# Two attention branches, one of them masked, with low-rank projections, residual and layer normalisation

A Trainium2 kernel in raw Bass, and a series of changes to it. Each change is traced through the code, then its result is given.

The kernel walks 16 pairs of batches, with the first and last step unrolled and the middle 14 in a `Fori` on every engine but sync, whose loop is partly not shown. For each pair the tensor engine forms projections, the scores that the maxima are taken from, the scores for the exponentials and weighted values in the PSUM banks SN, ST, PR and PV. The scalar engine takes exponentials and high parts, the vector engine takes maxima, low parts and normalisation, gpsimd spreads low parts and adds the residual, and the sync queue moves data. A prologue adds low-rank products from low_sb to the weights. Counting semaphores alone order the engines: in the pair loop a producer adds a fixed number per pair, and its consumer waits for a multiple of the pair index plus an offset; the prologue's waits are constants.

## The inputs

The reference program's inputs, by name, type and shape:

~~~text
x: float32 [32, 64, 512]
ctx_4096: float32 [32, 64, 512]
mask_Bx1x4096_ff1: float32 [32, 1, 512]
L0_xattn_Wq: float32 [512, 512]
L0_xattn_Aq: float32 [512, 16]
L0_xattn_Bq: float32 [16, 512]
L0_xattn_Wk: float32 [512, 128]
L0_xattn_Ak: float32 [512, 16]
L0_xattn_Bk: float32 [16, 128]
L0_xattn_Wv: float32 [512, 128]
L0_xattn_Av: float32 [512, 16]
L0_xattn_Bv: float32 [16, 128]
L0_xattn_Wo: float32 [512, 512]
L0_xattn_Ao: float32 [512, 16]
L0_xattn_Bo: float32 [16, 512]
L1_xattn_W_in: float32 [192, 64]
L1_xattn_b_in: float32 [192]
L1_xattn_W_out: float32 [64, 64]
L1_xattn_b_out: float32 [64]
~~~

## The kernel

This version passes the check below. Parts that the changes do not touch are left out, as marked.

~~~python
from contextlib import ExitStack
import concourse.bass as bass
from concourse import mybir
F32 = mybir.dt.float32
F32R = mybir.dt.float32r
BF16 = mybir.dt.bfloat16
ACT = mybir.ActivationFunctionType
ALU = mybir.AluOpType
AX_X = mybir.AxisListType.X
N, S, H = 32, 64, 512
PAIRS = N // 2
P = 128
KT = H // P
NKV, REP, HD = 8, 4, 16
R = 16
CH, NC, NH1, HD1 = 64, 8, 8, 8
QD = 32
SCALE0 = HD ** -0.5
SCALE1 = HD1 ** -0.5
LORA = 2.0
EPS = 1e-5
PARTS = 3
MROWS = 32 * PARTS
UNITS1, UNITS0 = NC, 4
UNITS = UNITS1 + UNITS0
RING = 4
LOWS = 16
LOW = LOWS * P + 2 * P + 2 * H
CONSTS = 24 + QD + S
SROWS = 3 * QD
def low_factors(t, n):
    a = t[:, n * P:(n + 1) * P]
    right = LOWS * P
    if n < 2 * KT:
        return a, t[:, right + (n % 2) * P:right + (n % 2 + 1) * P], P
    right += 2 * P + (0 if n < 3 * KT else H)
    return a, t[:, right:right + H], H
def build(nc, xT, xn, cT, cn, mask, wq, wkv, wo, low, w1, consts, folds, fold1, ones1, b1v, w1bias, out):
    with ExitStack() as ctx:
        def sb(name, shape, dt=F32):
            return ctx.enter_context(nc.sbuf_tensor(name, shape, dt))
        def ps(name, dt=F32):
            return ctx.enter_context(nc.psum_tensor(name, [P, H], dt))
        def sem(name):
            return ctx.enter_context(nc.semaphore(name))
        masked_dram = nc.dram_tensor("masked_rows", (PAIRS, 2 * NC, 2, 2 * CH), BF16, kind="Internal").ap()
        k0_dram = nc.dram_tensor("k0_parts", (2, P, 2 * S), F32, kind="Internal").ap()
        q0_dram = nc.dram_tensor("q0_parts", (2, P, REP * 2 * S), F32, kind="Internal").ap()
# ... lines 49 to 125 left out
        SN = [ps("sn0"), ps("sn1")]
        ST = [ps("st0"), ps("st1")]
        PR = [ps("pr0"), ps("pr1")]
        PV = [ps("pv0"), ps("pv1")]
# ... lines 130 to 199 left out
        BANK_MM = dict(start=True, stop=True)
        block = ctx.enter_context(nc.Block())
        def after(eng, signal, count):
            if not isinstance(count, int) or count > 0:
                eng.wait_ge(signal, count)
        @block.sync
        def _(sp):
            def load_x(j):
                sp.dma_start(xT_sb[:], xT[bass.ds(j * P, P)]).then_inc(ld_x, 16)
            def load_c(j):
                sp.dma_start(cT_sb[:], cT[bass.ds(j * P, P)]).then_inc(ld_c, 16)
            def load_cn(j):
                sp.dma_start(cn_sb[:], cn[bass.ds(j * P, P), :]).then_inc(ld_cn, 16)
            def load_rows(j):
                sp.dma_start(xn_sb[:], xn[bass.ds(j * P, P), :]).then_inc(ld_xn, 16)
                for n in range(2):
                    sp.dma_start(mk_sb[n * S:(n + 1) * S, :],
                                 mask[bass.ds(j * 2 + n, 1), :].to_broadcast([S, H])).then_inc(ld_mk, 16)
            def part_out(dram, m, part, ready, j, stored):
                sp.wait_ge(ready, j + 1)
                sp.dma_start(dram[m], part).then_inc(stored, 16)
            def stack(dst, dram, order, stored, j, done):
                sp.wait_ge(stored, j * 32 + 32)
                for k, m in enumerate(order):
                    sp.dma_start(dst[k * QD:(k + 1) * QD],
                                 dram[m].rearrange("(a p) n -> p a n", a=4)).then_inc(done, 16)
            def spread_qk1(j):
                after(sp, po_m1, j * 8)
                for m, (own, other, dst) in enumerate(((q1h, q1l, qs1), (k1l, k1h, ks1))):
                    sp.wait_ge(ac_qk1h, j * 2 + m + 1)
                    sp.wait_ge(dv_qk1l, j * 2 + m + 1)
                    for n in range(2):
                        rows, moved = slice(n * S, (n + 1) * S), slice((1 - n) * S, (2 - n) * S)
                        sp.dma_start(dst[rows, n, :], own[rows, :].bitcast(F32)).then_inc(ld_qk1, 16)
                        sp.dma_start(dst[moved, n, :], other[rows, :].bitcast(F32)).then_inc(ld_qk1, 16)
            def load_masked(j):
                sp.dma_start(fold1_sb[MROWS:MROWS + PARTS].rearrange("p a c n h t -> p (a c n h t)"),
                             masked_dram[bass.ds(j, 1)].rearrange("o a n k -> o (a n k)")
                             .to_broadcast([PARTS, 4 * NC * 2 * CH])).then_inc(ld_km, 16)
            load_cn(0)
            sp.dma_start(w1_sb[:], w1).then_inc(ld_first, 16)
            sp.dma_start(consts_sb[:], consts).then_inc(ld_first, 16)
            for n in range(2):
                sp.dma_start(mask_sb[n * PAIRS:(n + 1) * PAIRS],
                             mask.rearrange("(j n) h -> n j h", n=2)[n]).then_inc(ld_mask, 16)
            sp.dma_start(w1bias_sb[:], w1bias).then_inc(ld_bias, 16)
            sp.dma_start(b1v_sb[:], b1v).then_inc(ld_bias, 16)
            load_c(0)
            sp.wait_ge(set_mask, 2)
            for n in range(2):
                sp.dma_start(masked_dram[:, :, n, :], masked_sb[n * PAIRS:(n + 1) * PAIRS]
                             .rearrange("p a c h t -> p (a c) (h t)")).then_inc(st_km, 16)
            spread_qk1(0)
            for hp in range(2):
                for g in range(2):
                    sp.dma_start(fold1_sb[:, hp, g * 4:(g + 1) * 4].rearrange("p c n h t -> p (c n h t)"),
                                 fold1[:, hp]).then_inc(ld_fold, 16)
            for g in range(2):
                sp.dma_start(mT1[:, g, :], folds[:, 16, :]).then_inc(ld_fold, 16)
            sp.wait_ge(st_km, 16 * 2)
            sp.wait_ge(ld_fold, 16 * 7)
            load_masked(0)
            load_x(0)
            sp.wait_ge(pe_v1, 1)
            load_cn(1)
            load_rows(0)
            def step(i, more, more_cn):
                if more:
                    sp.wait_ge(pe_kv0, i + 1)
                    load_c(i + 1)
                after(sp, ld_k0, i * 48)
                part_out(k0_dram, 0, k0h[:].bitcast(F32).rearrange("p b t -> p (b t)"), ac_k0h, i, st_k0)
                part_out(k0_dram, 1, k0l[:].bitcast(F32).rearrange("p b t -> p (b t)"), dv_k0l, i, st_k0)
                after(sp, po_kb0, i * 2)
                stack(ks0[:].rearrange("p a b t -> p a (b t)"), k0_dram, (0, 0, 1), st_k0, i, ld_k0)
                after(sp, ld_q0, i * 48)
                part_out(q0_dram, 0, q0h[:].bitcast(F32).rearrange("p b r q -> p (b r q)"), ac_q0h, i, st_q0)
                part_out(q0_dram, 1, q0l[:].bitcast(F32).rearrange("p b r q -> p (b r q)"), dv_q0l, i, st_q0)
                if more:
                    sp.wait_ge(pe_q0, i + 1)
                    load_x(i + 1)
                stack(qs0[:].bitcast(F32).rearrange("p a b m -> p a (b m)"), q0_dram, (0, 1, 0), st_q0, i, ld_q0)
                if more:
                    spread_qk1(i + 1)
                after(sp, dv_out, i)
                if not isinstance(i, int) or i > 0:
                    sp.dma_start(out[bass.ds((i - 1) * P, P), :], res[:]).then_inc(st_out, 16)
                    load_rows(i)
                if more:
                    sp.wait_ge(pe_st, i * UNITS + UNITS1)
                    load_masked(i + 1)
                if more_cn:
                    sp.wait_ge(pe_v1, i + 2)
                    load_cn(i + 2)
# ... lines 294 to 297 left out
            step(PAIRS - 1, False, False)
            sp.wait_ge(dv_out, PAIRS)
            sp.dma_start(out[(PAIRS - 1) * P:PAIRS * P, :], res[:]).then_inc(st_out, 16)
            sp.wait_ge(st_out, 16 * PAIRS)
        @block.tensor
        def _(pe):
            mm = nc.tensor.matmul
            def project_q1(j):
                pe.wait_ge(ld_cn, j * 16 + 16)
                mm(PR[0][:], w1_sb[:, 0], cn_sb[:], **BANK_MM).then_inc(pe_qk1, 1)
            def project_k1():
                mm(PR[1][:], w1_sb[:, 1], cn_sb[:], **BANK_MM).then_inc(pe_qk1, 1)
            def project_v1(j, a, b):
                if a == 0:
                    after(pe, ac_ex, j * UNITS - 1)
                for c in range(a, b):
                    for dup in range(2):
                        last = mm(ST[0][dup * CH:(dup + 1) * CH, c * S:(c + 1) * S],
                                  cn_sb[:, c * CH:(c + 1) * CH], w1_sb[:, 2, dup * S:(dup + 1) * S], **BANK_MM)
                if b == NC:
                    last.then_inc(pe_v1, 1)
            pe.wait_ge(ld_first, 16 * 2)
            project_q1(0)
            project_k1()
            project_v1(0, 0, NC)
            def low_product(n, bank):
                a, b, w = low_factors(low_sb, n)
                mm(bank[:, 0:w], a, b, **BANK_MM).then_inc(set_bias, 1)
            pe.wait_ge(set_low, 16)
            for n in range(3 * KT):
                if n >= 2:
                    pe.wait_ge(set_w, n - 1)
                low_product(n, SN[n % 2])
            pe.wait_ge(set_w, 3 * KT - 1)
            pe.wait_ge(ld_bias, 16 * 2)
            mm(SN[0][:, 0:1], w1bias_sb[:], b1v_sb[:], **BANK_MM).then_inc(set_bias, 1)
            pe.wait_ge(set_w, 2 * KT)
            pe.wait_ge(ld_fold, 16 * 7)
            def step(i, first, more):
                def maxima1(c):
                    if c < 2:
                        after(pe, ac_w0, i * 2)
                    else:
                        pe.wait_ge(dv_mx, i * UNITS + c - 1)
                    for hp in range(2):
                        o = SN[c % 2][:, hp * 256:(hp + 1) * 256]
                        mm(o, qm1h[:, c, 2 * hp:2 * hp + 2, :].rearrange("p h q -> p (h q)"),
                           kb1h[:, c].rearrange("p a t -> p (a t)"), start=True, stop=False)
                        last = mm(o, negc_sb, fold1_sb[:, 0, c].rearrange("p n h t -> p (n h t)"),
                                  start=False, stop=True)
                    last.then_inc(pe_sn, 1)
                def maxima0(u):
                    b, rp = u // 2, u % 2
                    pe.wait_ge(dv_mx, i * UNITS + UNITS1 + u - 1)
                    mm(SN[u % 2][:], q0h[:, b, 2 * rp:2 * rp + 2, :].rearrange("p r q -> p (r q)"),
                       kb0h[:, b].rearrange("p g t -> p (g t)"), **BANK_MM).then_inc(pe_sn, 1)
                def project_q0(r):
                    for k in range(KT):
                        last = mm(PV[1][:, r * P:(r + 1) * P], wq_sb[:, k, r, :], xT_sb[:, k, :],
                                  start=(k == 0), stop=(k == KT - 1))
                    if r == REP - 1:
                        last.then_inc(pe_q0, 1)
                pe.wait_ge(ld_c, i * 16 + 16)
                after(pe, dv_n1, i * 2 - 1)
                for k in range(KT):
                    mm(PV[0][:, 0:P], wkv_sb[:, k, 0, :], cT_sb[:, k, :], start=(k == 0), stop=(k == KT - 1))
                if first:
                    pe.wait_ge(set_w, 3 * KT + 1)
                pe.wait_ge(ac_m1, i * 16 + 8)
                pe.wait_ge(ld_km, i * 16 + 16)
                maxima1(0)
                for b in range(2):
                    for k in range(KT):
                        for dup in range(2):
                            last = mm(PV[0][dup * S:(dup + 1) * S, P + b * S:P + (b + 1) * S],
                                      cT_sb[:, k, b * S:(b + 1) * S], wkv_sb[:, k, 1, dup * S:(dup + 1) * S],
                                      start=(k == 0), stop=(k == KT - 1))
                last.then_inc(pe_kv0, 1)
                maxima1(1)
                if not first:
                    outputs1(i - 1)
                else:
                    pe.wait_ge(dv_qk1l, 2)
                    for n in range(2):
                        low_product(3 * KT + n, PR[n])
                maxima1(2)
                pe.wait_ge(ld_x, i * 16 + 16)
                after(pe, dv_n1, i * 2)
                project_q0(0)
                maxima1(3)
                project_q0(1)
                pe.wait_ge(ac_m1, i * 16 + 16)
                maxima1(4)
                if first:
                    for n in range(2, 4):
                        pe.wait_ge(set_w, 3 * KT + n)
                        low_product(3 * KT + n, PR[n % 2])
                project_q0(2)
                maxima1(5)
                project_q0(3)
                maxima1(6)
                if first:
                    pe.wait_ge(set_w, LOWS + 1)
                if more:
                    after(pe, dv_y, i)
                    project_q1(i + 1)
                maxima1(7)
                if not first:
                    outputs0(i - 1, 0)
                pe.wait_ge(po_kb0, i * 2 + 1)
                pe.wait_ge(ac_q0h, i + 1)
                maxima0(0)
                maxima0(1)
                pe.wait_ge(dv_p1, i * 5 + 5)
                mt = ST[1][:].bitcast(BF16)
                for g in range(2):
                    nc.tensor.transpose(mt[0:MROWS, g * P:(g + 1) * P], m1p[:, g].rearrange("p a m -> p (a m)"),
                                        ident_sb).then_inc(pe_mt, 1)
                if not first:
                    outputs0(i - 1, 1)
                def scores1(c):
                    if c == 0:
                        pe.wait_ge(po_m1, i * 8 + 8)
                        pe.wait_ge(ac_mt, i * 3 + 2)
                        pe.wait_ge(ac_v1, i * 2 + 2)
                    elif c > 1:
                        pe.wait_ge(ac_ex, i * UNITS + c - 1)
                    for n in range(2):
                        o = ST[c % 2][:, n * 256:(n + 1) * 256]
                        kh = kb1h[:, c, 2 * n:2 * n + 2, :].rearrange("p h t -> p (h t)")
                        kx = kx1[:, c, 2 * n:2 * n + 2, :].rearrange("p h t -> p (h t)")
                        mm(o, kh, qm1h[:, c].rearrange("p h q -> p (h q)"), start=True, stop=False)
                        mm(o, kx, qx1[:, c, n].rearrange("p h q -> p (h q)"), start=False, stop=False)
                        for hp in range(2):
                            last = mm(o[:, hp * P:(hp + 1) * P],
                                      fold1_sb[:, hp, c, n].rearrange("p h t -> p (h t)"),
                                      mT1[:, c // 4, :], start=False, stop=(hp == 1))
                    last.then_inc(pe_st, 1)
                def values1(c):
                    if c == 0:
                        pe.wait_ge(ac_v0, i * 2 + 2)
                        pe.wait_ge(dv_k0l, i + 1)
                        pe.wait_ge(dv_q0l, i + 1)
                    pe.wait_ge(ac_ex, i * UNITS + c + 1)
                    for n in range(2):
                        for h in range(4):
                            last = mm(PV[c // 4][h * QD:(h + 1) * QD,
                                                 (n * 4 + c % 4) * CH:(n * 4 + c % 4 + 1) * CH],
                                      v1b[:, c, n, h, :],
                                      pT[:, c % RING, (n * 4 + h) * CH:(n * 4 + h + 1) * CH], **BANK_MM)
                    last.then_inc(pe_pv, 1)
                for c in range(NC):
                    scores1(c)
                    if c == 0 and more:
                        after(pe, dv_z, i)
                        project_k1()
                    if c < 2:
                        maxima0(2 + c)
                    if c >= 1:
                        values1(c - 1)
                    if c == 4:
                        pe.wait_ge(dv_p0, i * 5 + 5)
                        nc.tensor.transpose(SN[0][:].bitcast(BF16)[0:MROWS, 0:P],
                                            m0p[:].rearrange("p a m -> p (a m)"), ident_sb).then_inc(pe_mt, 1)
                def scores0(u):
# ... lines 463 to 465 left out
                        pe.wait_ge(ld_q0, i * 48 + 48)
                    pe.wait_ge(ac_ex, i * UNITS + UNITS1 + u - 1)
                    b = u // 2
                    for j in range(2):
                        pair = 2 * (u % 2) + j
                        o = ST[u % 2][:, j * 256:(j + 1) * 256]
                        mm(o, kx0[:, pair, b].rearrange("p g t -> p (g t)"), qs0[:, pair, b], start=True,
                           stop=False)
                        for rp in range(2):
                            last = mm(o[:, rp * P:(rp + 1) * P], fold0_sb[:, b, rp, pair, :], mT0[:],
                                      start=False, stop=(rp == 1))
                    last.then_inc(pe_st, 1)
                def values0(u):
                    pe.wait_ge(ac_ex, i * UNITS + UNITS1 + u + 1)
                    b = u // 2
                    for j in range(2):
                        pair = 2 * (u % 2) + j
                        rows = slice(pair * QD, (pair + 1) * QD)
                        pt = pT[:, u % RING, j * 256:(j + 1) * 256]
                        mm(SN[0][rows, b * 256:(b + 1) * 256], v0b[:, b, pair, :], pt, **BANK_MM)
                        last = mm(SN[1][rows, b * 256:(b + 1) * 256], ones0_sb, pt, **BANK_MM)
                    last.then_inc(pe_pv, 1)
                scores0(0)
                values1(NC - 1)
# ... lines 490 to 497 left out
            def outputs1(j):
                pe.wait_ge(dv_n1, j * 2 + 2)
                if not isinstance(j, int) or j < PAIRS - 1:
                    pe.wait_ge(ac_qk1h, j * 2 + 4)
                    pe.wait_ge(dv_qk1l, j * 2 + 4)
                for n in range(2):
                    last = mm(PR[0][n * S:(n + 1) * S, :], w1o_sb, o1n[:, n].rearrange("p g q -> p (g q)"),
                              **BANK_MM)
                last.then_inc(pe_o1, 1)
            def outputs0(j, half):
                if half == 0:
                    pe.wait_ge(ac_o0h, j + 1)
                    pe.wait_ge(po_o0l, j + 1)
                for r in (2 * half, 2 * half + 1):
                    oh = o0h[:, r].rearrange("p b q -> p (b q)")
                    ol = o0l[:, r].rearrange("p b q -> p (b q)")
                    mm(PR[1][:], oh, woh[:, r, :], start=(r == 0), stop=False)
                    mm(PR[1][:], oh, wol[:, r, :], start=False, stop=False)
                    last = mm(PR[1][:], ol, woh[:, r, :], start=False, stop=(r == REP - 1))
                if half == 1:
                    last.then_inc(pe_o0, 1)
            step(0, True, True)
            pe.wait_ge(set_wo, 2)
            with pe.Fori(1, PAIRS - 1) as i:
                step(i, False, True)
            step(PAIRS - 1, False, False)
            outputs1(PAIRS - 1)
            pe.wait_ge(dv_n0, PAIRS)
            for k in range(REP):
                last = mm(PR[1][:], o0[:, k].rearrange("p b q -> p (b q)"), wo_sb[:, k, :], start=(k == 0),
                          stop=(k == REP - 1))
            last.then_inc(pe_o0, 1)
        @block.scalar
        def _(act):
            f = nc.scalar.activation
            act.wait_ge(set_pool, 1)
            act.wait_ge(set_clear, 1)
            act.dma_start(low_sb[0:R, :], low).then_inc(set_low, 16)
            act.dma_start(wkv_sb[:], wkv).then_inc(ld_wkv, 16)
            act.dma_start(wq_sb[:], wq).then_inc(ld_wq, 16)
            act.dma_start(v1b[:], ones1).then_inc(ld_v1b, 16)
            def high_q1(j):
                after(act, ac_m1, j * 16)
                after(act, ld_qk1, j * 128)
                act.wait_ge(pe_qk1, j * 2 + 1)
                f(q1h[:], PR[0][:], ACT.Identity, bias=b1_sb[:, 0:1]).then_inc(ac_qk1h, 1)
            def high_k1(j):
                act.wait_ge(pe_qk1, j * 2 + 2)
                f(k1h[:], PR[1][:], ACT.Identity, bias=b1_sb[:, 1:2]).then_inc(ac_qk1h, 1)
            def mask_high1(j, group, a, b):
                chunks = slice(group * 4, group * 4 + 4)
                for m in range(a, b):
                    src, dst, sel = ((q1h, qm1h, selq_sb), (k1h, kb1h, selk_sb))[m // 4]
                    act.wait_ge(ac_qk1h, j * 2 + 2)
                    f(dst[:, chunks, m % 4, :],
                      src[:].bitcast(F32).rearrange("p (c q) -> p c q", c=NC)[:, chunks], ACT.Copy,
                      scale=sel[:, m % 4:m % 4 + 1]).then_inc(ac_m1, 1)
            def copy_v1(j):
                act.wait_ge(pe_v1, j + 1)
                for dup in range(2):
                    rows = slice(dup * CH, (dup + 1) * CH)
                    f(v1b[rows, :, :, :, dup * HD1:(dup + 1) * HD1].rearrange("p c n h d -> p c (n h) d"),
                      ST[0][rows].rearrange("p (c m d) -> p c m d", c=NC, d=HD1), ACT.Copy).then_inc(ac_v1, 1)
            def high_o0(j):
                act.wait_ge(dv_n0, j + 1)
                f(o0h[:].rearrange("p r b q -> p (r b q)"), o0[:].rearrange("p r b q -> p (r b q)"),
                  ACT.Copy).then_inc(ac_o0h, 1)
            act.wait_ge(ld_first, 16 * 2)
            high_q1(0)
            high_k1(0)
            mask_high1(0, 0, 0, 8)
            mask_high1(0, 1, 0, 8)
            act.wait_ge(ld_v1b, 16)
            copy_v1(0)
            act.dma_start(folds_sb[:], folds).then_inc(ld_fold, 16)
            act.dma_start(wo_sb[:], wo).then_inc(ld_wo, 16)
            def step(i, first, more):
                act.wait_ge(pe_kv0, i + 1)
                after(act, ld_k0, i * 48)
                f(k0h[:].rearrange("p b t -> p (b t)"), PV[0][:, 0:P], ACT.Copy).then_inc(ac_k0h, 1)
                if first:
                    act.wait_ge(set_pool, 2)
                for dup in range(2):
                    rows = slice(dup * S, (dup + 1) * S)
                    f(v0b[rows, :, :, dup * HD:(dup + 1) * HD],
                      PV[0][rows, P:2 * P].rearrange("p (b m d) -> p b m d", b=2, m=4),
                      ACT.Copy).then_inc(ac_v0, 1)
                if not first:
                    high_o0(i - 1)
                act.wait_ge(pe_q0, i + 1)
                after(act, ld_q0, i * 48)
                f(q0h[:].rearrange("p b r q -> p r b q"),
                  PV[1][:].rearrange("p (r b q) -> p r b q", r=REP, b=2), ACT.Copy).then_inc(ac_q0h, 1)
                if more:
                    high_q1(i + 1)
                mt = ST[1][:].bitcast(BF16)
                act.wait_ge(pe_mt, i * 3 + 2)
                for g in range(2):
                    f(mT1[0:MROWS, g, :], mt[0:MROWS, g * P:(g + 1) * P], ACT.Copy).then_inc(ac_mt, 1)
                def exps(u):
                    act.wait_ge(pe_st, i * UNITS + u + 1)
                    if u < RING:
                        after(act, pe_pv, i * UNITS)
                    else:
                        act.wait_ge(pe_pv, i * UNITS + u - RING + 1)
                    f(pT[:, u % RING, :], ST[u % 2][:], ACT.Exp,
                      scale=SCALE1 if u < UNITS1 else SCALE0).then_inc(ac_ex, 1)
                for u in range(UNITS1):
                    exps(u)
                    if more and u == 0:
                        high_k1(i + 1)
                    if more and u >= 4:
                        mask_high1(i + 1, 0, 2 * (u - 4), 2 * (u - 4) + 2)
                    if u == 4:
                        act.wait_ge(pe_mt, i * 3 + 3)
                        f(mT0[:], SN[0][:].bitcast(BF16)[0:MROWS, 0:P], ACT.Copy).then_inc(ac_mt, 1)
                for u in range(UNITS0):
                    exps(UNITS1 + u)
                    if more and u < UNITS0 - 1:
                        mask_high1(i + 1, 1, u, u + 1)
                act.wait_ge(pe_pv, i * UNITS + UNITS)
                after(act, dv_n0, i)
                f(sum0[:], SN[1][:], ACT.Copy).then_inc(ac_w0, 1)
                f(w0[:], SN[0][:], ACT.Copy).then_inc(ac_w0, 1)
                if more:
                    copy_v1(i + 1)
                if more:
                    mask_high1(i + 1, 1, 3, 8)
            step(0, True, True)
            with act.Fori(1, PAIRS - 1) as i:
                step(i, False, True)
            step(PAIRS - 1, False, False)
        @block.gpsimd
        def _(pool):
            g = nc.gpsimd
            g.memset(low_sb[:, 0:LOW // 2], 0.0).then_inc(set_pool, 1)
            g.memset(v0b[:], 0.0).then_inc(set_pool, 1)
            g.memset(minus_half[:], -0.5).then_inc(set_pool, 1)
            def set_out(dst, src, sel, blocks, width, done):
                shape = [src.shape[0], blocks, sel.shape[1], width]
                g.tensor_tensor(dst, src.unsqueeze(2).to_broadcast(shape),
                                sel.unsqueeze(1).unsqueeze(3).to_broadcast(shape), ALU.mult).then_inc(done, 1)
            def set_low1(j, group):
                chunks = slice(group * 4, group * 4 + 4)
                pool.wait_ge(ld_qk1, j * 128 + 128)
                for n in range(2):
                    set_out(qx1[:, chunks, n], qs1[:, n].rearrange("p (c q) -> p c q", c=NC)[:, chunks], selq_sb,
                            4, CH, po_m1)
                for n in range(2):
                    set_out(kx1[:, chunks, 2 * n:2 * n + 2],
                            ks1[:, n].rearrange("p (c t) -> p c t", c=NC)[:, chunks], selh_sb, 4, CH, po_m1)
            pool.wait_ge(ld_first, 16 * 2)
            set_low1(0, 0)
            set_low1(0, 1)
            pool.wait_ge(set_pool, 3)
            def low_o0(j):
                pool.wait_ge(ac_o0h, j + 1)
                g.tensor_tensor(o0l[:], o0[:], o0h[:].bitcast(F32), ALU.subtract).then_inc(po_o0l, 1)
            def residual(j):
                pool.wait_ge(ld_xn, j * 16 + 16)
                pool.wait_ge(dv_y, j + 1)
                g.tensor_tensor(y[:], y1[:], xn_sb[:], ALU.add).then_inc(po_y, 1)
            def deviation(j):
                pool.wait_ge(dv_st, j * 2 + 2)
                g.tensor_tensor(rstd[:], vare[:], minus_half[:], ALU.pow).then_inc(po_rstd, 1)
            def step(i, first, more):
                pool.wait_ge(ac_k0h, i + 1)
                set_out(kb0h[:], k0h[:].bitcast(F32), sel0_sb, 2, S, po_kb0)
                if not first:
                    low_o0(i - 1)
                    residual(i - 1)
                pool.wait_ge(ld_k0, i * 48 + 48)
                set_out(kx0[:].rearrange("p a b g t -> p (a b) g t"), ks0[:].rearrange("p a b t -> p (a b) t"),
                        selg_sb, 8, S, po_kb0)
                if not first:
                    deviation(i - 1)
                if more:
                    for group in range(2):
                        pool.wait_ge(pe_st, i * UNITS + 4 * group + 4)
                        set_low1(i + 1, group)
            step(0, True, True)
            with pool.Fori(1, PAIRS - 1) as i:
                step(i, False, True)
            step(PAIRS - 1, False, False)
            residual(PAIRS - 1)
            deviation(PAIRS - 1)
        @block.vector
        def _(dve):
            v = nc.vector
            v.memset(low_sb[:, LOW // 2:], 0.0).then_inc(set_clear, 1)
            dve.wait_ge(ld_mask, 16 * 2)
            for hp in range(2):
                v.tensor_scalar(masked_sb[:, hp], mask_sb[:].rearrange("p (c t) -> p c t", c=NC).unsqueeze(2)
                                .to_broadcast([N, NC, 2, CH]), 0.0, None, ALU.is_le).then_inc(set_mask, 1)
            def low_qk1(j):
                after(dve, ld_qk1, j * 128)
                for m, (hi, lo) in enumerate(((q1h, q1l), (k1h, k1l))):
                    dve.wait_ge(ac_qk1h, j * 2 + m + 1)
                    v.scalar_tensor_tensor(out=lo[:], in0=PR[m][:], scalar=b1_sb[:, m:m + 1],
                                           in1=hi[:].bitcast(F32), op0=ALU.add,
                                           op1=ALU.subtract).then_inc(dv_qk1l, 1)
            dve.wait_ge(ld_first, 16 * 2)
            low_qk1(0)
            def whole(w, n, bank, loaded):
                dve.wait_ge(loaded, 16)
                dve.wait_ge(set_bias, n + 1 if n < 3 * KT else n + 2)
                v.scalar_tensor_tensor(out=w, in0=bank[:, 0:w.shape[1]], scalar=LORA, in1=w, op0=ALU.mult,
                                       op1=ALU.add).then_inc(set_w, 1)
# ... lines 706 to 709 left out
            dve.wait_ge(set_bias, 3 * KT + 1)
            v.tensor_tensor(b1_sb[:, 3:4], SN[0][:, 0:1], b1_sb[:, 2:3], ALU.add).then_inc(set_w, 1)
            def whole_out(r):
                whole(wo_sb[:, r, :], 3 * KT + r, PR[r % 2], ld_wo)
            def split_out():
                flat = "p r n -> p (r n)"
                dve.wait_ge(set_w, LOWS + 1)
                v.tensor_copy(woh[:].rearrange(flat), wo_sb[:].rearrange(flat)).then_inc(set_wo, 1)
                dve.wait_ge(set_wo, 1)
                v.tensor_tensor(wol[:].rearrange(flat), wo_sb[:].rearrange(flat),
                                woh[:].bitcast(F32).rearrange(flat), ALU.subtract).then_inc(set_wo, 1)
            def alone():
                dve.wait_ge(ld_mask, 16)
            def split3(m, p, r, done, at):
                v.tensor_copy(p[0], m).then_inc(done, 1)
                dve.wait_ge(done, at + 1)
                v.tensor_tensor(r[0], m, p[0], ALU.subtract).then_inc(done, 1)
                dve.wait_ge(done, at + 2)
                v.tensor_copy(p[1], r[0]).then_inc(done, 1)
                dve.wait_ge(done, at + 3)
                v.tensor_tensor(r[1], r[0], p[1], ALU.subtract).then_inc(done, 1)
                dve.wait_ge(done, at + 4)
                v.tensor_copy(p[2], r[1]).then_inc(done, 1)
            def reciprocal0(j, a, b):
                dve.wait_ge(ac_w0, j * 2 + 1)
                for k in range(a, b):
                    v.reciprocal(rec0[:, k * P:(k + 1) * P], sum0[:, k * P:(k + 1) * P]).then_inc(dv_r0, 1)
            def normalise0(j):
                dve.wait_ge(ac_w0, j * 2 + 2)
                dve.wait_ge(dv_r0, j * 4 + 4)
                v.tensor_tensor(o0[:].rearrange("p r b q -> p b r q"),
                                w0[:].rearrange("p (b r q) -> p b r q", b=2, r=REP),
                                rec0[:].rearrange("p (b r q) -> p b r q", b=2, r=REP),
                                ALU.mult).then_inc(dv_n0, 1)
            def masked_y(j):
                dve.wait_ge(pe_o1, j + 1)
                dve.wait_ge(ld_mk, j * 32 + 32)
                v.scalar_tensor_tensor(out=y1[:], in0=PR[0][:], scalar=b1_sb[:, 3:4], in1=mk_sb[:], op0=ALU.add,
                                       op1=ALU.mult).then_inc(dv_y, 1)
            def sum_z(j):
                dve.wait_ge(po_y, j + 1)
                dve.wait_ge(pe_o0, j + 1)
                v.tensor_tensor(z[:], PR[1][:], y[:], ALU.add).then_inc(dv_z, 1)
            def statistics(j):
                dve.wait_ge(dv_z, j + 1)
                v.bn_stats(stats[:], z[:]).then_inc(dv_bn, 1)
                alone()
                dve.wait_ge(dv_bn, j + 1)
                v.bn_aggr(mv[:], stats[:]).then_inc(dv_st, 1)
                dve.wait_ge(dv_st, j * 2 + 1)
                v.tensor_scalar(vare[:], mv[:, 1:2], EPS, None, ALU.add).then_inc(dv_st, 1)
            def normalise(j):
                dve.wait_ge(po_rstd, j + 1)
                after(dve, st_out, j * 16)
                v.tensor_scalar(res[:], z[:], mv[:, 0:1], rstd[:, 0:1], ALU.subtract,
                                ALU.mult).then_inc(dv_out, 1)
            def step(i, first, more):
                for u in range(UNITS1):
                    if u < 4 and not first:
                        reciprocal0(i - 1, u, u + 1)
                    dve.wait_ge(pe_sn, i * UNITS + u + 1)
                    v.tensor_reduce(m1[:, u // 4, (u % 4) * 8:(u % 4) * 8 + 8],
                                    SN[u % 2][:].rearrange("p (m t) -> p m t", t=CH), AX_X,
                                    ALU.max).then_inc(dv_mx, 1)
                    if u in (1, 2, 4, 5) and first:
                        whole_out({1: 0, 2: 1, 4: 2, 5: 3}[u])
                    if u == 3 and not first:
                        normalise0(i - 1)
                    if u == 4 and not first:
                        masked_y(i - 1)
                    if u == 3:
                        dve.wait_ge(ac_v0, i * 2 + 2)
                        after(dve, ld_k0, i * 48)
                        v.tensor_tensor(k0l[:].rearrange("p b t -> p (b t)"), PV[0][:, 0:P],
                                        k0h[:].bitcast(F32).rearrange("p b t -> p (b t)"),
                                        ALU.subtract).then_inc(dv_k0l, 1)
                dve.wait_ge(dv_mx, i * UNITS + UNITS1)
                split3(m1[:], [m1p[:, :, k, :] for k in range(PARTS)], [m1r[:, k] for k in range(2)], dv_p1,
                       i * 5)
                for u in range(UNITS0):
                    dve.wait_ge(pe_sn, i * UNITS + UNITS1 + u + 1)
                    v.tensor_reduce(m0[:, u * NKV:(u + 1) * NKV],
                                    SN[u % 2][:].rearrange("p (m t) -> p m t", t=S), AX_X,
                                    ALU.max).then_inc(dv_mx, 1)
                    if u == 1 and not first:
                        sum_z(i - 1)
                    if u == 1:
                        dve.wait_ge(ac_q0h, i + 1)
                        after(dve, ld_q0, i * 48)
                        v.tensor_tensor(q0l[:].rearrange("p b r q -> p r b q"),
                                        PV[1][:].rearrange("p (r b q) -> p r b q", r=REP, b=2),
                                        q0h[:].bitcast(F32).rearrange("p b r q -> p r b q"),
                                        ALU.subtract).then_inc(dv_q0l, 1)
                    if u == 2 and more:
                        low_qk1(i + 1)
                dve.wait_ge(dv_mx, i * UNITS + UNITS)
                split3(m0[:], [m0p[:, k, :] for k in range(PARTS)], [m0r[:, k] for k in range(2)], dv_p0,
                       i * 5)
                if first:
                    split_out()
                else:
                    statistics(i - 1)
                    normalise(i - 1)
                for k in range(2):
                    alone()
                    dve.wait_ge(pe_pv, i * UNITS + 4 * k + 4)
                    v.stream_shuffle(sum1[:], PV[k][:], [j % 16 + 16 for j in range(32)]).then_inc(dv_s1, 1)
                    dve.wait_ge(dv_s1, i * 2 + k + 1)
                    v.reciprocal(rec1[:], sum1[:]).then_inc(dv_r1, 1)
                    dve.wait_ge(dv_r1, i * 2 + k + 1)
                    v.tensor_tensor(o1n[:, :, k, :], PV[k][:].rearrange("p (n q) -> p n q", n=2),
                                    rec1[:].rearrange("p (n q) -> p n q", n=2), ALU.mult).then_inc(dv_n1, 1)
# ... lines 822 to 831 left out
def lay_out(inp):
    import numpy as np
    def bf16(a):
        return (np.asarray(a, np.float32).view(np.uint32) >> 16).astype(np.uint16)
    x, c = np.asarray(inp["x"]), np.asarray(inp["ctx_4096"])
    def turned(a):
        return np.ascontiguousarray(a.reshape(PAIRS, P, KT, P).transpose(0, 3, 2, 1)).reshape(PAIRS * P, KT, P)
    def by_r(a, axis):
        s = a.shape
        a = a.reshape(s[:axis] + (NKV, REP, HD) + s[axis + 1:])
        return np.swapaxes(a, axis, axis + 1).reshape(s)
    def by_half(a):
        return a.reshape(-1, 4, 2, HD).transpose(0, 2, 1, 3).reshape(-1, P)
# ... lines 845 to 856 left out
    C = 64
# ... lines 858 to 872 left out
    biases = [np.tile(b, 2).reshape(P, 1) for b in (bin_[0:C], bin_[C:2 * C], bout, np.zeros(C, np.float32))]
# ... lines 874 to 910 left out
def kernel(**inputs):
    import concourse.bacc as _bacc
    from concourse.bass_utils import run_bass_kernel_spmd as _run
    nc = _bacc.Bacc("TRN2", target_bir_lowering=False, num_devices=1)
    arrays = lay_out(inputs)
    args = {k: nc.dram_tensor(f"in_{k}", a.shape, mybir.dt.from_np(a.dtype), kind="ExternalInput").ap()
            for k, a in arrays.items()}
    out = nc.dram_tensor("out", (N * S, H), F32, kind="ExternalOutput").ap()
    build(nc, out=out, **args)
    r = _run(nc, [{f"in_{k}": a for k, a in arrays.items()}], core_ids=[0])
    return r.results[0]["out"].reshape(N, S, H)
~~~

## The check

Each version is built for the chip and then run in the instruction-level simulator with its race detector on. The run must end, and the outputs must be finite and agree with the reference within bounds. A version can fail by a data race (a PSUM bank conflict among them), a semaphore race, a deadlock, NaN or inf, wrong values, a read of memory that it has not written, or a refusal by the build. The simulator fills memory that was never written with NaN and refuses most reads of bytes that still belong to an earlier tile.

## Change 1, to the kernel above

~~~diff
--- before.py
+++ after.py
@@ -239,27 +239,35 @@
             load_cn(0)
             sp.dma_start(w1_sb[:], w1).then_inc(ld_first, 16)
             sp.dma_start(consts_sb[:], consts).then_inc(ld_first, 16)
+            sp.wait_ge(set_pool, 1)
+            sp.wait_ge(set_clear, 1)
+            sp.dma_start(low_sb[0:R, :], low).then_inc(set_low, 16)
+            sp.dma_start(wkv_sb[:], wkv).then_inc(ld_wkv, 16)
             for n in range(2):
                 sp.dma_start(mask_sb[n * PAIRS:(n + 1) * PAIRS],
                              mask.rearrange("(j n) h -> n j h", n=2)[n]).then_inc(ld_mask, 16)
+            sp.dma_start(wq_sb[:], wq).then_inc(ld_wq, 16)
+            sp.dma_start(v1b[:], ones1).then_inc(ld_v1b, 16)
             sp.dma_start(w1bias_sb[:], w1bias).then_inc(ld_bias, 16)
             sp.dma_start(b1v_sb[:], b1v).then_inc(ld_bias, 16)
-            load_c(0)
             sp.wait_ge(set_mask, 2)
             for n in range(2):
                 sp.dma_start(masked_dram[:, :, n, :], masked_sb[n * PAIRS:(n + 1) * PAIRS]
                              .rearrange("p a c h t -> p (a c) (h t)")).then_inc(st_km, 16)
-            spread_qk1(0)
+            load_c(0)
             for hp in range(2):
                 for g in range(2):
                     sp.dma_start(fold1_sb[:, hp, g * 4:(g + 1) * 4].rearrange("p c n h t -> p (c n h t)"),
                                  fold1[:, hp]).then_inc(ld_fold, 16)
+            sp.dma_start(folds_sb[:], folds).then_inc(ld_fold, 16)
             for g in range(2):
                 sp.dma_start(mT1[:, g, :], folds[:, 16, :]).then_inc(ld_fold, 16)
             sp.wait_ge(st_km, 16 * 2)
             sp.wait_ge(ld_fold, 16 * 7)
             load_masked(0)
             load_x(0)
+            sp.dma_start(wo_sb[:], wo).then_inc(ld_wo, 16)
+            spread_qk1(0)
             sp.wait_ge(pe_v1, 1)
             load_cn(1)
             load_rows(0)
@@ -417,11 +425,13 @@
                     outputs0(i - 1, 1)
                 def scores1(c):
                     if c == 0:
-                        pe.wait_ge(po_m1, i * 8 + 8)
+                        pe.wait_ge(po_m1, i * 8 + 4)
                         pe.wait_ge(ac_mt, i * 3 + 2)
                         pe.wait_ge(ac_v1, i * 2 + 2)
                     elif c > 1:
                         pe.wait_ge(ac_ex, i * UNITS + c - 1)
+                    if c == 4:
+                        pe.wait_ge(po_m1, i * 8 + 8)
                     for n in range(2):
                         o = ST[c % 2][:, n * 256:(n + 1) * 256]
                         kh = kb1h[:, c, 2 * n:2 * n + 2, :].rearrange("p h t -> p (h t)")
@@ -530,12 +540,6 @@
         @block.scalar
         def _(act):
             f = nc.scalar.activation
-            act.wait_ge(set_pool, 1)
-            act.wait_ge(set_clear, 1)
-            act.dma_start(low_sb[0:R, :], low).then_inc(set_low, 16)
-            act.dma_start(wkv_sb[:], wkv).then_inc(ld_wkv, 16)
-            act.dma_start(wq_sb[:], wq).then_inc(ld_wq, 16)
-            act.dma_start(v1b[:], ones1).then_inc(ld_v1b, 16)
             def high_q1(j):
                 after(act, ac_m1, j * 16)
                 after(act, ld_qk1, j * 128)
@@ -569,8 +573,6 @@
             mask_high1(0, 1, 0, 8)
             act.wait_ge(ld_v1b, 16)
             copy_v1(0)
-            act.dma_start(folds_sb[:], folds).then_inc(ld_fold, 16)
-            act.dma_start(wo_sb[:], wo).then_inc(ld_wo, 16)
             def step(i, first, more):
                 act.wait_ge(pe_kv0, i + 1)
                 after(act, ld_k0, i * 48)
@@ -630,7 +632,7 @@
         @block.gpsimd
         def _(pool):
             g = nc.gpsimd
-            g.memset(low_sb[:, 0:LOW // 2], 0.0).then_inc(set_pool, 1)
+            g.memset(low_sb[:], 0.0).then_inc(set_pool, 1)
             g.memset(v0b[:], 0.0).then_inc(set_pool, 1)
             g.memset(minus_half[:], -0.5).then_inc(set_pool, 1)
             def set_out(dst, src, sel, blocks, width, done):
@@ -663,6 +665,9 @@
             def step(i, first, more):
                 pool.wait_ge(ac_k0h, i + 1)
                 set_out(kb0h[:], k0h[:].bitcast(F32), sel0_sb, 2, S, po_kb0)
+                if first:
+                    set_low1(0, 0)
+                    set_low1(0, 1)
                 if not first:
                     low_o0(i - 1)
                     residual(i - 1)
~~~

The scalar queue's initial loads move to the sync queue, spread_qk1(0) moves later, gpsimd's memset covers all of low_sb, scores1 splits its po_m1 wait, and gpsimd's first step calls set_low1(0, 0) and set_low1(0, 1). Two things are to be checked: whether all writes to low_sb are ordered against each other, and whether po_m1 counts exactly eight set_low1 outputs per pair.

LOW is 16 * 128 + 256 + 1024 = 3328 columns. `g.memset(low_sb[:], 0.0)` writes all of them, and `v.memset(low_sb[:, LOW // 2:], 0.0)` still writes columns 1664 to 3327. Each is the first instruction in its engine's block, with no wait in front. The sync queue waits for set_pool and set_clear before it loads low_sb, so the load follows both memsets, but neither memset waits for the other. Two unordered writes share 1664 columns: a data race. Both write 0.0 and the load comes after, so a chip would hold the same bytes; the check's rule is what breaks.

One set_low1 call makes four set_out calls, each adding 1 to po_m1. The calls before `pool.wait_ge(set_pool, 3)` remain and the first step repeats them, so pair 0 gives 16 instead of 8. Pair 1's waits at 12 and 16 are then met by pair 0, and qx1 and kx1 are rewritten while scores1 may read them. That fault needs ld_qk1 at 128, long after the opening memsets.

Verdict: it fails with a data race.

Result: the version failed with a data race.

~~~text
RaceCondition: Single-core race (core 0)
WRITE(low_sb) without proper synchronization with prior op WRITE(low_sb) which is Pool instruction #5, but this WRITE is only synchronized with Pool instructions through #4.
Prior Instruction I-1783 :  PL Memset out=[dt.float32@low_sb_set:[[3328, 128], [1, 3328]]] mode=Const constant=0  update:S[set_pool]++1
Current Instruction I-1898 : DVE Memset out=[dt.float32@low_sb_set+1664:[[3328, 128], [1, 1664]]] mode=Const constant=0  update:S[set_clear]++1
~~~

## Change 2, to the kernel above

~~~diff
--- before.py
+++ after.py
@@ -239,27 +239,35 @@
             load_cn(0)
             sp.dma_start(w1_sb[:], w1).then_inc(ld_first, 16)
             sp.dma_start(consts_sb[:], consts).then_inc(ld_first, 16)
+            sp.wait_ge(set_pool, 1)
+            sp.wait_ge(set_clear, 1)
+            sp.dma_start(low_sb[0:R, :], low).then_inc(set_low, 16)
+            sp.dma_start(wkv_sb[:], wkv).then_inc(ld_wkv, 16)
             for n in range(2):
                 sp.dma_start(mask_sb[n * PAIRS:(n + 1) * PAIRS],
                              mask.rearrange("(j n) h -> n j h", n=2)[n]).then_inc(ld_mask, 16)
+            sp.dma_start(wq_sb[:], wq).then_inc(ld_wq, 16)
+            sp.dma_start(v1b[:], ones1).then_inc(ld_v1b, 16)
             sp.dma_start(w1bias_sb[:], w1bias).then_inc(ld_bias, 16)
             sp.dma_start(b1v_sb[:], b1v).then_inc(ld_bias, 16)
-            load_c(0)
             sp.wait_ge(set_mask, 2)
             for n in range(2):
                 sp.dma_start(masked_dram[:, :, n, :], masked_sb[n * PAIRS:(n + 1) * PAIRS]
                              .rearrange("p a c h t -> p (a c) (h t)")).then_inc(st_km, 16)
-            spread_qk1(0)
+            load_c(0)
             for hp in range(2):
                 for g in range(2):
                     sp.dma_start(fold1_sb[:, hp, g * 4:(g + 1) * 4].rearrange("p c n h t -> p (c n h t)"),
                                  fold1[:, hp]).then_inc(ld_fold, 16)
+            sp.dma_start(folds_sb[:], folds).then_inc(ld_fold, 16)
             for g in range(2):
                 sp.dma_start(mT1[:, g, :], folds[:, 16, :]).then_inc(ld_fold, 16)
             sp.wait_ge(st_km, 16 * 2)
             sp.wait_ge(ld_fold, 16 * 7)
             load_masked(0)
             load_x(0)
+            sp.dma_start(wo_sb[:], wo).then_inc(ld_wo, 16)
+            spread_qk1(0)
             sp.wait_ge(pe_v1, 1)
             load_cn(1)
             load_rows(0)
@@ -396,12 +404,12 @@
                 maxima1(5)
                 project_q0(3)
                 maxima1(6)
+                maxima1(7)
                 if first:
                     pe.wait_ge(set_w, LOWS + 1)
                 if more:
                     after(pe, dv_y, i)
                     project_q1(i + 1)
-                maxima1(7)
                 if not first:
                     outputs0(i - 1, 0)
                 pe.wait_ge(po_kb0, i * 2 + 1)
@@ -417,11 +425,13 @@
                     outputs0(i - 1, 1)
                 def scores1(c):
                     if c == 0:
-                        pe.wait_ge(po_m1, i * 8 + 8)
+                        pe.wait_ge(po_m1, i * 8 + 4)
                         pe.wait_ge(ac_mt, i * 3 + 2)
                         pe.wait_ge(ac_v1, i * 2 + 2)
                     elif c > 1:
                         pe.wait_ge(ac_ex, i * UNITS + c - 1)
+                    if c == 4:
+                        pe.wait_ge(po_m1, i * 8 + 8)
                     for n in range(2):
                         o = ST[c % 2][:, n * 256:(n + 1) * 256]
                         kh = kb1h[:, c, 2 * n:2 * n + 2, :].rearrange("p h t -> p (h t)")
@@ -448,11 +458,11 @@
                     last.then_inc(pe_pv, 1)
                 for c in range(NC):
                     scores1(c)
+                    if c < 2:
+                        maxima0(2 + c)
                     if c == 0 and more:
                         after(pe, dv_z, i)
                         project_k1()
-                    if c < 2:
-                        maxima0(2 + c)
                     if c >= 1:
                         values1(c - 1)
                     if c == 4:
@@ -530,12 +540,6 @@
         @block.scalar
         def _(act):
             f = nc.scalar.activation
-            act.wait_ge(set_pool, 1)
-            act.wait_ge(set_clear, 1)
-            act.dma_start(low_sb[0:R, :], low).then_inc(set_low, 16)
-            act.dma_start(wkv_sb[:], wkv).then_inc(ld_wkv, 16)
-            act.dma_start(wq_sb[:], wq).then_inc(ld_wq, 16)
-            act.dma_start(v1b[:], ones1).then_inc(ld_v1b, 16)
             def high_q1(j):
                 after(act, ac_m1, j * 16)
                 after(act, ld_qk1, j * 128)
@@ -569,8 +573,6 @@
             mask_high1(0, 1, 0, 8)
             act.wait_ge(ld_v1b, 16)
             copy_v1(0)
-            act.dma_start(folds_sb[:], folds).then_inc(ld_fold, 16)
-            act.dma_start(wo_sb[:], wo).then_inc(ld_wo, 16)
             def step(i, first, more):
                 act.wait_ge(pe_kv0, i + 1)
                 after(act, ld_k0, i * 48)
@@ -607,22 +609,23 @@
                     if more and u == 0:
                         high_k1(i + 1)
                     if more and u >= 4:
-                        mask_high1(i + 1, 0, 2 * (u - 4), 2 * (u - 4) + 2)
+                        mask_high1(i + 1, 0, u - 4, u - 3)
                     if u == 4:
                         act.wait_ge(pe_mt, i * 3 + 3)
                         f(mT0[:], SN[0][:].bitcast(BF16)[0:MROWS, 0:P], ACT.Copy).then_inc(ac_mt, 1)
                 for u in range(UNITS0):
                     exps(UNITS1 + u)
                     if more and u < UNITS0 - 1:
-                        mask_high1(i + 1, 1, u, u + 1)
+                        mask_high1(i + 1, 0, u + 4, u + 5)
                 act.wait_ge(pe_pv, i * UNITS + UNITS)
                 after(act, dv_n0, i)
                 f(sum0[:], SN[1][:], ACT.Copy).then_inc(ac_w0, 1)
                 f(w0[:], SN[0][:], ACT.Copy).then_inc(ac_w0, 1)
                 if more:
+                    mask_high1(i + 1, 0, 7, 8)
                     copy_v1(i + 1)
                 if more:
-                    mask_high1(i + 1, 1, 3, 8)
+                    mask_high1(i + 1, 1, 0, 8)
             step(0, True, True)
             with act.Fori(1, PAIRS - 1) as i:
                 step(i, False, True)
@@ -647,8 +650,6 @@
                     set_out(kx1[:, chunks, 2 * n:2 * n + 2],
                             ks1[:, n].rearrange("p (c t) -> p c t", c=NC)[:, chunks], selh_sb, 4, CH, po_m1)
             pool.wait_ge(ld_first, 16 * 2)
-            set_low1(0, 0)
-            set_low1(0, 1)
             pool.wait_ge(set_pool, 3)
             def low_o0(j):
                 pool.wait_ge(ac_o0h, j + 1)
@@ -663,6 +664,9 @@
             def step(i, first, more):
                 pool.wait_ge(ac_k0h, i + 1)
                 set_out(kb0h[:], k0h[:].bitcast(F32), sel0_sb, 2, S, po_kb0)
+                if first:
+                    set_low1(0, 0)
+                    set_low1(0, 1)
                 if not first:
                     low_o0(i - 1)
                     residual(i - 1)
~~~

Initial loads move to the sync queue, spread_qk1(0) and the first set_low1 calls move later, scores1 splits its po_m1 wait, two tensor-engine pairs swap order, and mask_high1 calls are spread out. Two things are to be checked: whether every sync-queue wait up to spread_qk1(0) can be met, and whether ac_m1 at i * 16 + 8 covers exactly the group 0 slices of qm1h and kb1h.

Before `spread_qk1(0)` the sync queue waits for set_pool and set_clear at 1, raised by the first memsets of gpsimd and vector, which wait for nothing. set_mask at 2 needs ld_mask at 32, from two loads issued above it. st_km at 32 comes from the two stores just issued. ld_fold at 112 comes from seven loads on this queue: four of fold1_sb, one of folds_sb, two of mT1. Inside the call, ac_qk1h and dv_qk1l need project_q1(0) and project_k1, fed by the queue's first three loads. Every wait can be met.

For pair i + 1 the scalar engine issues group 0 slices m = 0 to 3 at u = 4 to 7, m = 4 to 6 in the UNITS0 loop, then m = 7, and only then group 1. Pair 0 also takes group 0 first. The queue is strict FIFO and a pair adds 16, so i * 16 + 8 stands for exactly group 0. These writes start after pe_st reaches i * UNITS + 5, when scores1 has finished reading chunks 0 to 3. gpsimd likewise runs set_low1 for group 0 before group 1, four counts of po_m1 each, so i * 8 + 4 covers chunks 0 to 3 of qx1 and kx1, and scores1(4) waits for the other four. The moved set_low1(0, 0) and set_low1(0, 1) wait for ac_k0h and ld_qk1, and neither needs po_m1.

Verdict: it passes the check.

Result: the version passed the check.

## Change 3, on top of change 2

~~~diff
--- before.py
+++ after.py
@@ -350,9 +350,10 @@
                     for hp in range(2):
                         o = SN[c % 2][:, hp * 256:(hp + 1) * 256]
                         mm(o, qm1h[:, c, 2 * hp:2 * hp + 2, :].rearrange("p h q -> p (h q)"),
-                           kb1h[:, c].rearrange("p a t -> p (a t)"), start=True, stop=False)
-                        last = mm(o, negc_sb, fold1_sb[:, 0, c].rearrange("p n h t -> p (n h t)"),
-                                  start=False, stop=True)
+                           kb1h[:, c].rearrange("p a t -> p (a t)"), start=(hp == 0), stop=False)
+                    for hp in range(2):
+                        last = mm(SN[c % 2][:, hp * 256:(hp + 1) * 256], negc_sb,
+                                  fold1_sb[:, 0, c].rearrange("p n h t -> p (n h t)"), start=False, stop=(hp == 1))
                     last.then_inc(pe_sn, 1)
                 def maxima0(u):
                     b, rp = u // 2, u % 2
@@ -436,12 +437,14 @@
                         o = ST[c % 2][:, n * 256:(n + 1) * 256]
                         kh = kb1h[:, c, 2 * n:2 * n + 2, :].rearrange("p h t -> p (h t)")
                         kx = kx1[:, c, 2 * n:2 * n + 2, :].rearrange("p h t -> p (h t)")
-                        mm(o, kh, qm1h[:, c].rearrange("p h q -> p (h q)"), start=True, stop=False)
+                        mm(o, kh, qm1h[:, c].rearrange("p h q -> p (h q)"), start=(n == 0), stop=False)
                         mm(o, kx, qx1[:, c, n].rearrange("p h q -> p (h q)"), start=False, stop=False)
+                    for n in range(2):
+                        o = ST[c % 2][:, n * 256:(n + 1) * 256]
                         for hp in range(2):
                             last = mm(o[:, hp * P:(hp + 1) * P],
                                       fold1_sb[:, hp, c, n].rearrange("p h t -> p (h t)"),
-                                      mT1[:, c // 4, :], start=False, stop=(hp == 1))
+                                      mT1[:, c // 4, :], start=False, stop=(n == 1 and hp == 1))
                     last.then_inc(pe_st, 1)
                 def values1(c):
                     if c == 0:
~~~

In maxima1 and scores1, only the first half of a bank keeps start=True, and the fold products run after both halves' first products. Two things are to be checked: whether the second half's first matmul in SN or ST finds its written-bits clear, and whether the matmul that increments pe_sn or pe_st is still the last to write its bank.

In maxima1 the hp == 0 product writes columns 0 to 255 of `SN[c % 2]` on 128 partitions with start=True, and the hp == 1 product writes columns 256 to 511 with start=False. The Trainium skill, on "PSUM — Partial Sum Buffer", says a start clears the bits of the whole 2 KiB bank in every quadrant written, while a write sets only its own columns. The tile is 512 fp32 wide, one bank, so the second half finds clear bits and overwrites. In scores1 the n == 0 products touch columns 0 to 255 only, so the n == 1 `kh` product also overwrites, and its `kx` product then adds.

The fold products follow, two in maxima1 and four of 128 columns in scores1, all start=False onto set bits. `last` is rebound by each, so it ends as the final one issued. Matmuls complete in program order, so pe_sn rises after four writes and pe_st after eight. stop=True sits on that same call, closing the group before the bank's next start.

Verdict: it passes the check.

Result: the version passed the check.

## Change 4, on top of change 3

~~~diff
--- before.py
+++ after.py
@@ -437,14 +437,12 @@
                         o = ST[c % 2][:, n * 256:(n + 1) * 256]
                         kh = kb1h[:, c, 2 * n:2 * n + 2, :].rearrange("p h t -> p (h t)")
                         kx = kx1[:, c, 2 * n:2 * n + 2, :].rearrange("p h t -> p (h t)")
-                        mm(o, kh, qm1h[:, c].rearrange("p h q -> p (h q)"), start=(n == 0), stop=False)
+                        mm(o, kh, qm1h[:, c].rearrange("p h q -> p (h q)"), start=True, stop=False)
                         mm(o, kx, qx1[:, c, n].rearrange("p h q -> p (h q)"), start=False, stop=False)
-                    for n in range(2):
-                        o = ST[c % 2][:, n * 256:(n + 1) * 256]
                         for hp in range(2):
                             last = mm(o[:, hp * P:(hp + 1) * P],
                                       fold1_sb[:, hp, c, n].rearrange("p h t -> p (h t)"),
-                                      mT1[:, c // 4, :], start=False, stop=(n == 1 and hp == 1))
+                                      mT1[:, c // 4, :], start=False, stop=(hp == 1))
                     last.then_inc(pe_st, 1)
                 def values1(c):
                     if c == 0:
@@ -461,11 +459,11 @@
                     last.then_inc(pe_pv, 1)
                 for c in range(NC):
                     scores1(c)
-                    if c < 2:
-                        maxima0(2 + c)
                     if c == 0 and more:
                         after(pe, dv_z, i)
                         project_k1()
+                    if c < 2:
+                        maxima0(2 + c)
                     if c >= 1:
                         values1(c - 1)
                     if c == 4:
@@ -482,11 +480,14 @@
                     for j in range(2):
                         pair = 2 * (u % 2) + j
                         o = ST[u % 2][:, j * 256:(j + 1) * 256]
-                        mm(o, kx0[:, pair, b].rearrange("p g t -> p (g t)"), qs0[:, pair, b], start=True,
+                        mm(o, kx0[:, pair, b].rearrange("p g t -> p (g t)"), qs0[:, pair, b], start=(j == 0),
                            stop=False)
+                    for j in range(2):
+                        pair = 2 * (u % 2) + j
+                        o = ST[u % 2][:, j * 256:(j + 1) * 256]
                         for rp in range(2):
                             last = mm(o[:, rp * P:(rp + 1) * P], fold0_sb[:, b, rp, pair, :], mT0[:],
-                                      start=False, stop=(rp == 1))
+                                      start=False, stop=(j == 1 and rp == 1))
                     last.then_inc(pe_st, 1)
                 def values0(u):
                     pe.wait_ge(ac_ex, i * UNITS + UNITS1 + u + 1)
~~~

scores1 returns to one start=True group per half, project_k1 goes back before maxima0(2), and scores0 sets start only for j == 0, with its fold products after both halves. Two things are to be checked: whether scores0's j == 1 product meets clear written-bits across its ST columns, and whether project_k1's dv_z wait can be met before maxima0(2) is issued.

In scores0 `o` spans 128 partitions of `ST[u % 2]`, columns 0 to 255 for j == 0 and 256 to 511 for j == 1, together one 2 KiB bank. `start=(j == 0)` clears the written-bits of that whole bank and sets them again only in columns 0 to 255. The j == 1 product therefore overwrites clear columns, and the four fold products of 128 columns add to set ones. The last carries stop=True and pe_st. In scores1 the n == 0 half now ends with stop=True before the n == 1 start; that start clears bits, not data, and nothing adds to the first half again.

For i > 0, project_k1 waits for dv_z at i, raised by sum_z(i - 1) after the vector engine's u == 1 reduce. That reduce needs maxima0(1), and sum_z needs pe_o0 at i from outputs0(i - 1, 1); the tensor engine issues both before scores1(0). po_y at i needs masked_y(i - 1), which follows outputs1(i - 1), also earlier. None of them needs maxima0(2), so the wait is met.

Verdict: it passes the check.

Result: the version passed the check.
